# A change to a kernel

A Trainium2 kernel in raw Bass. Each change is traced through the code before it is run; then its result is given, and at the end why.

## The inputs

From the reference program:

~~~python
kernel_name = 'mk_audio_tower_d2_tok_audfeat512_r4_c8bde2'
~~~

The reference program's inputs, by name, type and shape:

~~~text
x: float32 [16, 750, 64]
L0_tok_W: float32 [128, 320]
L0_tok_b: float32 [128]
L0_tok_gamma: float32 [128]
L0_tok_beta: float32 [128]
L0_attn_Wg: float32 [384, 128]
L0_attn_bg: float32 [384]
L0_attn_Wlr: float32 [1, 128]
L0_attn_blr: float32 [1]
L0_attn_Wo: float32 [128, 128]
L0_attn_bo: float32 [128]
L0_ffn_gate_weight: float32 [128, 16]
L0_ffn_w1: float32 [16, 128, 128]
L0_ffn_b1: float32 [16, 128]
L0_ffn_w2: float32 [16, 128, 128]
L0_ffn_b2: float32 [16, 128]
L1_attn_video_embeds: float32 [64, 12, 128]
L1_attn_ln1_g: float32 [128]
L1_attn_ln1_b: float32 [128]
L1_attn_Wq: float32 [128, 128]
L1_attn_bq: float32 [128]
L1_attn_Wk: float32 [128, 128]
L1_attn_bk: float32 [128]
L1_attn_Wv: float32 [128, 128]
L1_attn_bv: float32 [128]
L1_attn_Wo: float32 [128, 128]
L1_attn_bo: float32 [128]
L1_attn_Wl: float32 [128, 128]
L1_attn_bl: float32 [128]
L1_attn_ln2_g: float32 [128]
L1_attn_ln2_b: float32 [128]
L1_attn_ln3_g: float32 [128]
L1_attn_ln3_b: float32 [128]
L1_ffn_gate_w: float32 [128, 8]
L1_ffn_gate_b: float32 [8]
L1_ffn_w1: float32 [8, 128, 256]
L1_ffn_b1: float32 [8, 256]
L1_ffn_w2: float32 [8, 256, 128]
L1_ffn_b2: float32 [8, 128]
~~~

## The kernel

This version passes the check below. Parts that the changes do not touch are left out, as marked.

~~~python
from contextlib import ExitStack
import numpy as np
import concourse.bass as bass
from concourse import mybir
ALU = mybir.AluOpType
ACT = mybir.ActivationFunctionType
F32 = mybir.dt.float32
BF16 = mybir.dt.bfloat16
AX_X = mybir.AxisListType.X
P = 128
B = 16
T_IN = 750
CTX = 5
T = T_IN - CTX + 1
C = 128
NC = 6
LAST = T - (NC - 1) * P
TP = NC * P
NCH = B * NC
PAIRS = B // 2
HALF_T = T // 2
EVEN = ((0, HALF_T + 1), (HALF_T + 1, HALF_T - 1))
GC = 3
# ... lines 24 to 28 left out
CAP = T // E0 * 2
# ... lines 30 to 42 left out
    def sb(name, shape, dt=F32):
        return stack.enter_context(nc.sbuf_tensor(name, shape, dt))
    def sem(name):
        taken.append(stack.enter_context(nc.semaphore(name)))
        return taken[-1]
# ... lines 48 to 52 left out
def conv_phase(nc, k):
    stack, sb, sem = phase_scope(nc, k)
    with stack:
# ... lines 56 to 73 left out
        with nc.Block() as block:
# ... lines 75 to 123 left out
            def _(act):
# ... lines 125 to 134 left out
                for b in range(B):
                    if b + 2 < B:
                        high(b + 2)
                    for half in range(2):
                        act.wait_ge(conv_ps, 2 * b + half + 1)
                        at, wide = EVEN[half]
                        nc.scalar.activation(yT[:, b, at:at + wide], k.ps[:, b % 2 * 2 + half, 0:wide], ACT.Relu,
                                             bias=k.conv_b[:, 0:1]).then_inc(conv_relu, 1)
                act.wait_ge(bn_chain, 1)
                nc.scalar.activation(bsc[:, 0:1], bmv[:, 1:2], ACT.Sqrt, bias=k.eps[:, 0:1]).then_inc(bn_sqrt, 1)
            @block.vector
            def _(dve):
# ... lines 147 to 169 left out
                dve.wait_ge(stats, 2 * B)
# ... lines 171 to 180 left out
        with nc.Block() as block:
# ... lines 182 to 188 left out
            def _(dve):
# ... lines 190 to 194 left out
                for b in range(B):
                    dve.wait_ge(tr_ps, b + 1)
                    nc.vector.tensor_scalar(yn[:, b % 2, 0:T], yT[:, b, :], bsc[:, 2:3], bsc[:, 3:4],
                                            ALU.mult, ALU.add).then_inc(yn_ready, 1)
# ... lines 199 to 202 left out
                dve.wait_ge(counted, B)
# ... lines 204 to 228 left out
def norm_phase(nc, k, tag, twice=False, shift=False):
    stack, sb, sem = phase_scope(nc, k)
    with stack:
# ... lines 232 to 236 left out
        with nc.Block() as block:
# ... lines 238 to 270 left out
            def _(act):
                act.wait_ge(chain, chain0 + 7)
                nc.scalar.activation(tmp[:, 2, :], tmp[:, 1, :], ACT.Sqrt, bias=k.eps[:, 0:1]).then_inc(rooted, 1)
                if twice:
                    act.wait_ge(chain, chain0 + 10)
                    nc.scalar.activation(tmp[:, 2, :], tmp[:, 3, :], ACT.Sqrt, bias=k.eps[:, 0:1]).then_inc(rooted, 1)
# ... lines 277 to 280 left out
class NormTranspose:
# ... lines 282 to 286 left out
    def norm(self, i, g, src):
# ... lines 288 to 321 left out
def delta_phase(nc, k):
    stack, sb, sem = phase_scope(nc, k)
    with stack:
# ... lines 325 to 391 left out
        with nc.Block() as block:
            @block.vector
            def _(dve):
                def norm(i, g):
# ... lines 396 to 402 left out
                def keys_values(i, q, m):
                    dve.wait_ge(kv_ps, i * 12 + (m + 1))
                    nc.vector.tensor_tensor(kvl[:, q, m, :], k.ps[:, front_bank(m % 4), 0:2 * C + 1],
                                            k.kvl_b[:, :], ALU.add).then_inc(kv_ready, 1)
# ... lines 407 to 475 left out
                def body(i, p, before_last, last_pair):
# ... lines 477 to 496 left out
                    for par in range(2):
                        dve.wait_ge(m_ps, i * 2 + (par + 1))
                        nc.vector.tensor_tensor(bb[:, par, :], k.ps[:, par * 4, 0:P], k.bo0[:, :],
                                                ALU.add).then_inc(bb_ready, 1)
                    dve.wait_ge(bb_ready, i * 2 + 2)
                    for g in range(4):
# ... lines 503 to 505 left out
                        nc.vector.tensor_tensor(yb[:, g], k.ps[:, par * 4 + g % 2, 0:GW].rearrange("p (c t) -> p c t", t=P),
                                                bc(bb[:, par, :], GC), ALU.add).then_inc(yb_ready, 1)
# ... lines 508 to 527 left out
                dve.wait_ge(counted, B)
            @block.gpsimd
            def _(pool):
# ... lines 531 to 542 left out
                def added(i):
                    for g in range(4):
                        b, c0 = i * 2 + g // 2, (g % 2) * GC
                        pool.wait_ge(yb_ready, i * 4 + (g + 5))
                        nc.gpsimd.tensor_tensor(k.h[:, b, c0:c0 + GC, :], k.h[:, b, c0:c0 + GC, :], yb[:, g],
                                                ALU.add).then_inc(h_ready, 1)
# ... lines 549 to 651 left out
            def _(pe):
                def front(i, q, kind, x):
                    bank = front_bank(x % 4)
                    if kind == "turn":
                        pe.wait_ge(normed, i * 4 + (x + 1))
                        if not isinstance(i, int) or i:
                            pe.wait_ge(near, i * 2)
                        for j in range(GC):
                            last = nc.tensor.transpose(k.ps[:, bank, j * P:(j + 1) * P], xl[:, x, j, :], k.ident[:, :])
                        last.then_inc(turned, 1)
                    elif kind == "keys":
                        if x < 4:
                            pe.wait_ge(moved, i * 4 + (x + 1))
                        else:
                            pe.wait_ge(kv_ready, i * 12 + (x - 3))
                        nc.tensor.matmul(k.ps[:, bank, 0:2 * C + 1], xT[:, q, x // NC, (x % NC) * P:(x % NC + 1) * P],
                                         k.wkvl[:, :], start=True, stop=True).then_inc(kv_ps, 1)
                    elif kind == "unit":
                        if x == 0:
                            pe.wait_ge(kv_ready, i * 12 + 12)
                        pe.wait_ge(kh_ready, i * 4 + (x + 1))
                        for j in range(GC):
                            last = nc.tensor.transpose(k.ps[:, bank, j * P:(j + 1) * P], kh[:, q, x * GC + j, :],
                                                       k.ident[:, :])
                        last.then_inc(kT_ps, 1)
                    else:
                        pe.wait_ge(kT_ready, i * 4 + (x + 1))
                        for j in range(GC):
                            kc = kT[:, q, x * GC + j, :]
                            last = nc.tensor.matmul(k.ps[:, bank, j * P:(j + 1) * P], kc, kc, start=True, stop=True)
                        last.then_inc(gram_ps, 1)
# ... lines 683 to 787 left out
class ExpertOrder:
    TILES = 2 * E0 * CAP // P
    BATCHES = 6
# ... lines 791 to 825 left out
    def front(self):
        out, batches = [], 0
        for e in range(E0 + 2):
            if e < E0:
                while batches < min(self.BATCHES, self.batches_for(e) + 1):
                    out.append(("gathered", batches))
                    batches += 1
                out.append(("hidden", e))
            if e >= 2:
                out.append(("output", e - 2))
        return out
    def units(self):
# ... lines 838 to 843 left out
        for p in range(PAIRS):
            front, done = self.front() if p + 1 < PAIRS else [], 0
# ... lines 846 to 862 left out
def expert_choice_phase(nc, k):
    stack, sb, sem = phase_scope(nc, k)
    with stack:
# ... lines 866 to 869 left out
        TILES = order.TILES
        HT = TILES * PAIRS // 2
# ... lines 872 to 883 left out
        HP = PAIRS // 2
# ... lines 885 to 887 left out
        places = sb("places", [P, rounds * 8], mybir.dt.uint32)
# ... lines 889 to 892 left out
        place = sb("place", [P, 2 * HT])
# ... lines 894 to 907 left out
        got = [sem(f"got{g}") for g in range(order.BATCHES)]
# ... lines 909 to 923 left out
        with nc.Block() as block:
# ... lines 925 to 948 left out
            def _(dve):
# ... lines 950 to 960 left out
                def softmax(hf):
# ... lines 962 to 964 left out
                    nc.vector.tensor_reduce(top, part, AX_X, ALU.max).then_inc(chain, 1)
# ... lines 966 to 969 left out
                    nc.vector.tensor_reduce(total, part, AX_X, ALU.add).then_inc(chain, 1)
# ... lines 971 to 978 left out
                def pick(hf, n):
# ... lines 980 to 987 left out
                    elif step == 1:
                        nc.vector.max_index(places[:, r * 8:(r + 1) * 8], best, AF[hf]).then_inc(picked, 1)
                    else:
                        nc.vector.match_replace(AF[hf], best, AF[hf], -1.0).then_inc(picked, 1)
                    if n == PICKS - 1:
                        dve.wait_ge(picked, (hf + 1) * PICKS)
                        nc.vector.tensor_copy(pack[:, hf, 0, :], places[:, :]).then_inc(packed, 1)
# ... lines 995 to 1003 left out
                for p, kind, x in units:
# ... lines 1005 to 1024 left out
                    elif kind == "added":
# ... lines 1026 to 1029 left out
                        if s == 0:
                            hh = k.h[:, b, 0:GC, :]
                            nc.vector.tensor_tensor(hh, hh, bank, ALU.add).then_inc(h_added, 1)
                        else:
                            hh = k.h[:, b, GC:NC - 1, :]
                            nc.vector.tensor_tensor(hh, hh, bank[:, 0:GC - 1, :], ALU.add)
                            hh = k.h[0:LAST, b, NC - 1, :]
                            nc.vector.tensor_tensor(hh, hh, bank[0:LAST, GC - 1, :], ALU.add).then_inc(h_added, 1)
# ... lines 1038 to 1041 left out
                dve.wait_ge(counted, 2 * B)
            @block.gpsimd
            def _(pool):
                def rows_of(hf):
# ... lines 1046 to 1048 left out
                    nc.gpsimd.tensor_tensor(rowf[:, :], place[:, hf * HT:(hf + 1) * HT],
                                            base[:, hf * HT:(hf + 1) * HT], ALU.add).then_inc(row_ready, 1)
# ... lines 1051 to 1053 left out
                for p in range(PAIRS):
# ... lines 1055 to 1058 left out
                    for g in range(order.BATCHES):
# ... lines 1060 to 1062 left out
                        for j, tile in enumerate(lows + highs):
                            col = column(p, tile)
                            nc.gpsimd.indirect_dma_start(
                                out=xg[:, 4 * g + j, :], out_offset=None, in_=k.xs,
                                in_offset=bass.IndirectOffsetOnAxis(ap=rowu[:, col:col + 1], axis=0),
                            ).then_inc(got[g], 16)
            @block.scalar
            def _(act):
                def normed(i, g):
                    act.wait_ge(nt.turned, (i - 1) * 4 + (g + 1))
                    act.wait_ge(kept[g], i * 16 * (1 + g % 2))
                    for j in range(GC):
                        at = chunk(i, g, j)
                        last = nc.scalar.activation(nt.xl[:, g, j, :], k.h[:, at // NC, at % NC, :], ACT.Identity,
                                                    bias=k.mean[:, at:at + 1], scale=k.rstd[:, at:at + 1])
                    last.then_inc(nt.normed, 1)
                def logits(i):
# ... lines 1080 to 1091 left out
                for i in range(PAIRS):
                    nt.scalar(act, i)
                    ahead = HP <= i + 1 < PAIRS
# ... lines 1095 to 1114 left out
                for p, kind, x in units:
# ... lines 1116 to 1125 left out
                    elif kind == "hidden":
# ... lines 1127 to 1130 left out
                        nc.scalar.activation(hid[:, n % 4, :], k.ps[:, 3, 0:EW],
                                             ACT.Gelu_apprx_tanh, bias=k.b1_0[:, x:x + 1]).then_inc(hid_ready, 1)
                    elif kind == "output":
# ... lines 1134 to 1139 left out
                        nc.scalar.activation(expert_major(p)[:, :, x * CAP:(x + 1) * CAP],
                                             k.ps[:, 4, 0:EW].rearrange(
                                                 "p (b n) -> p b n", b=2),
                                             ACT.Identity, bias=k.b2_0[:, x:x + 1]).then_inc(o_ready, 1)
# ... lines 1144 to 1161 left out
            def _(pe):
# ... lines 1163 to 1195 left out
                for p, kind, x in units:
                    if kind == "rows":
                        turn_rows(x)
                    elif kind == "gathered":
                        n = p * order.BATCHES + x
                        pe.wait_ge(got[x], 16 * order.count(x) * (p + 1))
# ... lines 1202 to 1261 left out
def video_phase(nc, k):
    stack, sb, sem = phase_scope(nc, k)
    with stack:
# ... lines 1265 to 1274 left out
        with nc.Block() as block:
# ... lines 1276 to 1282 left out
            def _(dve):
# ... lines 1284 to 1298 left out
                for s in range(3):
                    dve.wait_ge(v_ps, s + 1)
                    ps = k.ps[:, 4 + s, :].rearrange("p (v d) -> p v d", d=C)
                    nc.vector.tensor_tensor(k.Vd[:, s * 4:(s + 1) * 4, :], ps,
                                            k.bv[:, None, :].to_broadcast([P, 4, C]), ALU.add).then_inc(laid, 1)
# ... lines 1304 to 1307 left out
            def _(act):
                act.wait_ge(stats, 2 * NC)
                nc.scalar.activation(r1[:, :], mv[:, :, 1], ACT.Sqrt, bias=k.eps[:, 0:1]).then_inc(rooted, 1)
                act.wait_ge(vt_ps, 1)
                nc.scalar.activation(vT[:, :], k.psf[:, 0:NC * P], ACT.Identity, scale=k.g1[:, 0:1],
                                     bias=k.b1n[:, 0:1]).then_inc(vt_ready, 1)
# ... lines 1314 to 1329 left out
def attention_phase(nc, k):
    stack, sb, sem = phase_scope(nc, k)
    with stack:
# ... lines 1333 to 1357 left out
        def place(n, hd):
# ... lines 1359 to 1365 left out
        with nc.Block() as block:
            @block.vector
            def _(dve):
                nc.vector.tensor_scalar(bq8[:], k.bq[:, 0:1], 0.125, None, ALU.mult).then_inc(q_bias, 1)
                nc.vector.memset(one[:], 1.0).then_inc(q_bias, 1)
                for n in range(NCH + 7):
# ... lines 1372 to 1376 left out
                    if 0 <= w < NCH:
# ... lines 1378 to 1380 left out
                        nc.vector.tensor_reduce(den[:, w % 2, :], t2[:].rearrange("p v t -> p t v"), AX_X,
                                                ALU.add).then_inc(summed, 1)
# ... lines 1383 to 1393 left out
            def _(act):
                def norm(i, g):
# ... lines 1396 to 1401 left out
                def query(i, g, bank):
                    act.wait_ge(q_ps, i * 4 + g + 1)
                    nc.scalar.activation(qT[:, g // 2, (g % 2) * GW:(g % 2 + 1) * GW], k.ps[:, bank, 0:GW],
                                         ACT.Identity, scale=0.125, bias=bq8[:, 0:1]).then_inc(q_ready, 1)
# ... lines 1406 to 1443 left out
            def _(pool):
                for n in range(NCH):
# ... lines 1446 to 1449 left out
                    nc.gpsimd.tensor_tensor(t1[:], e[:, 0:6], e[:, 6:12], ALU.add).then_inc(tree, 1)
# ... lines 1451 to 1453 left out
                    nc.gpsimd.tensor_tensor(t2[:], t1[:, 0:3], t1[:, 3:6], ALU.add).then_inc(tree, 1)
            @block.tensor
            def _(pe):
# ... lines 1457 to 1465 left out
                for n in range(NCH + 5):
                    a = n - 4
                    logits, values = n < NCH, 0 <= a < NCH
# ... lines 1469 to 1474 left out
                    for v in range(FR):
                        if logits:
                            if v % FB == 0 and n >= 2:
                                pe.wait_ge(e_ready, 3 * (n - 2) + v // FB + 1)
                            for hd in range(2):
                                last = nc.tensor.matmul(
                                    lbanks(n)[place(n, hd), v, :], k.Kt[half(hd), v, :],
# ... lines 1482 to 1485 left out
                        if values:
                            for hd in range(2):
                                last = nc.tensor.matmul(
                                    k.ps[half(hd), 6, 0:P], k.Vd[place(a, hd), v, half(hd)],
                                    eb[place(a, hd), a % 4, v, :], start=(v == 0), stop=(v == FR - 1))
# ... lines 1491 to 1508 left out
                    if 0 <= o < NCH:
# ... lines 1510 to 1512 left out
                        elif before:
                            pe.wait_ge(q_ready, before[0] * 4 + before[1] + 1)
                        elif o:
                            pe.wait_ge(o_ready, o)
                        nc.tensor.matmul(k.ps[:, 7, 0:P], one[0:1, :], k.bo1[0:1, :], start=True, stop=False)
                        nc.tensor.matmul(k.ps[:, 7, 0:P], aT[:, o % 2, :], k.wo1[:, :],
# ... lines 1519 to 1535 stand in the diff
            G = first + s // 2
            if s % 2 == 0 and s // 2 + 1 < self.GROUPS:
                out.append(("tiles", G + 1))
            out.append(("hidden", 2 * first + s))
            out += ahead[s * len(ahead) // steps:(s + 1) * len(ahead) // steps]
            if s:
# ... lines 1542 to 1548 stand in the diff
def tail_phase(nc, k):
    stack, sb, sem = phase_scope(nc, k)
    with stack:
        I32, U32 = mybir.dt.int32, mybir.dt.uint32
        order = TailPlan()
        plan = order.all()
        TILES, GROUPS = order.TILES, order.GROUPS
        HALVES = 2 * GROUPS
        SENT = 16 * 2 * 2 * NC
# ... lines 1558 to 1564 left out
        mean, rstd = sb("t_mean", [P, 2, NC]), sb("t_rstd", [P, 2, NC])
        lg, l2, pr = (sb("t_" + x, [P, NC, E1]) for x in ("lg", "l2", "pr"))
# ... lines 1567 to 1573 stand in the diff
        zero = sb("t_zero", [P, P])
        steps = sb("t_steps", [P, 12 + 32 + 64])
# ... lines 1576 to 1578 left out
        need, ends, begins = (sb("t_" + x, [P, E1]) for x in ("need", "ends", "begins"))
        upto = sb("t_upto", [P, E1, E1])
# ... lines 1581 to 1591 stand in the diff
        ys = sb("t_ys", [P, 2, 4, C])
        w1_own = sb("t_w1_own", [P, 2, 2, 2 * P])
        yg = sb("t_yg", [P, 2, 2 * NC, C])
        limits, tile_no, below = steps[:, 0:12], steps[:, 12:12 + TILES], steps[:, 44:108]
# ... lines 1596 to 1598 left out
        x_ps, x_ready, lg_ps, lg_taken, apart, expd = (
            sem("t_" + x) for x in ("x_ps", "x_ready", "lg_ps", "lg_taken", "apart", "expd"))
        ranked, weighed, place_ps, place_taken, placed, owned = (
            sem("t_" + x) for x in ("ranked", "weighed", "place_ps", "place_taken", "placed", "owned"))
        w_ps, w_ready, b_ps, b_added = (sem("t_" + x) for x in ("w_ps", "w_ready", "b_ps", "b_added"))
        sent, got = sem("t_sent"), [sem("t_got0"), sem("t_got1")]
        tile_in = [sem(f"t_tile_in{r}") for r in range(3)]
        kept = [sem("t_kept0"), sem("t_kept1")]
        w1_ready = sem("t_w1_ready")
        tile_ps, tile_ready, h_ps, h_ready, y_ps, y_ready, combined, dv = (
            sem("t_" + x) for x in ("tile_ps", "tile_ready", "h_ps", "h_ready", "y_ps", "y_ready", "combined", "dv"))
# ... lines 1610 to 1618 left out
        with nc.Block() as block:
            @block.sync
            def _(sp):
# ... lines 1622 to 1625 left out
                for x in k.sorted_x:
                    sp.dma_start(x.rearrange("(r p) d -> p r d", p=P),
                                 zero[:, None, :].to_broadcast([P, TILES, P])).then_inc(blank, 16)
                def tiles_in(G):
                    p, g = divmod(G, GROUPS)
                    if g == 0:
                        sp.wait_ge(sent, SENT * (p + 1))
                    if G >= 3:
                        sp.wait_ge(tile_ps, G - 2)
                    t = order.tiles(g)
                    sp.dma_start(xs[:, G % 3, 0:len(t), :],
                                 k.sorted_x[p % 2][t[0] * P:(t[-1] + 1) * P, :].rearrange("(j p) d -> p j d", p=P)
                                 ).then_inc(tile_in[G % 3], 16)
                def result(b):
                    sp.wait_ge(combined, b + 1)
                    sp.dma_start(k.out[b, 0:T - LAST, :].rearrange("(c p) d -> p c d", p=P),
                                 k.h[:, b, 0:NC - 1, :]).then_inc(k.stored, 16)
                    sp.dma_start(k.out[b, T - LAST:T, :], k.h[0:LAST, b, NC - 1, :]).then_inc(k.stored, 16)
                for G in range(3):
                    tiles_in(G)
                for G in range(PAIRS * GROUPS):
                    p, g = divmod(G, GROUPS)
                    t = order.tiles(g)
                    sp.wait_ge(y_ready, G + 1)
                    if g == 0 and p >= 2:
                        for q in range(2):
                            sp.wait_ge(got[q], SENT // 2 * (p - 1))
                    sp.dma_start(k.sorted_y[p % 2][t[0] * P:(t[-1] + 1) * P, :].rearrange("(j p) d -> p j d", p=P),
# ... lines 1654 to 1664 stand in the diff
                def shift(b):
                    for g in range(2):
                        hh = k.h[:, b, halves(g), :]
                        last = nc.gpsimd.tensor_tensor(hh, hh, bc(k.b3n), ALU.add)
                    last.then_inc(shifted, 1)
                def send(p):
                    pool.wait_ge(placed, p + 1)
                    pool.wait_ge(normed_x, 4 * (p + 1))
                    if p >= 2:
                        for r in range(3):
                            pool.wait_ge(tile_in[r], 16 * ((GROUPS * (p - 1) - r + 2) // 3))
                    for m in range(2 * NC):
                        n = rows(m % NC)
# ... lines 1678 to 1691 stand in the diff
                        pool.wait_ge(kept[r], 16 * (GROUPS // 2) * (p + 1))
                    if p:
                        pool.wait_ge(combined, 2 * p)
                nc.gpsimd.memset(zero[:], 0.0).then_inc(made, 1)
                nc.gpsimd.memset(wt[:], 0.0).then_inc(made, 1)
                nc.gpsimd.memset(both[:], 0.0).then_inc(made, 1)
# ... lines 1698 to 1714 stand in the diff
            def _(dve):
                n = [0]
# ... lines 1717 to 1720 left out
                def linear_sum(b):
                    for g in range(2):
                        dve.wait_ge(lin_ps, 2 * b + g + 1)
                        nc.vector.tensor_tensor(ol[:, b % 2, halves(g), :], group(k.ps[:, g, 0:GW]), bc(k.bl),
                                                ALU.add).then_inc(summed, 1)
# ... lines 1726 to 1729 left out
                def variance(b, w):
                    me, ve, mo, vo = (stats[:, w, :, x] for x in (1, 2, 4, 5))
                    nc.vector.tensor_tensor(nv[:, 0, :], me, mo, ALU.add)
                    nc.vector.tensor_tensor(nv[:, 1, :], me, mo, ALU.subtract)
                    link(nc.vector.tensor_tensor(nv[:, 2, :], ve, vo, ALU.add))
                    nc.vector.tensor_scalar(mean[:, w, :], nv[:, 0, :], 0.5, None, ALU.mult)
                    nc.vector.tensor_tensor(nv[:, 3, :], nv[:, 1, :], nv[:, 1, :], ALU.mult)
                    link(nc.vector.tensor_scalar(nv[:, 2, :], nv[:, 2, :], 1.0 / C, EPS, ALU.mult, ALU.add))
                    nc.vector.scalar_tensor_tensor(out=nv[:, 1, :], in0=nv[:, 3, :], scalar=0.25, in1=nv[:, 2, :],
                                                   op0=ALU.mult, op1=ALU.add).then_inc(varied, 1)
                    dve.wait_ge(rooted, 2 * b + w + 1)
                def norm_sum(b):
# ... lines 1742 to 1748 left out
                    for c in range(NC):
                        x = k.h[:, b, c, :]
                        last = nc.vector.scalar_tensor_tensor(out=x, in0=ol[:, b % 2, c, :], scalar=rstd[:, 0, c:c + 1],
                                                              in1=x, op0=ALU.mult, op1=ALU.add)
                    last.then_inc(added, 1)
                    dve.wait_ge(added, b + 1)
                def norm_tokens(b):
                    for c in range(NC):
                        last = nc.vector.bn_stats(stats[:, 1, c, :], k.h[:, b, c, :])
                    link(last)
                    variance(b, 1)
                    if b % 2 == 0 and b >= 4:
                        dve.wait_ge(sent, SENT * (b // 2 - 1))
                    for c in range(NC):
                        last = nc.vector.tensor_scalar(xl[b % 4][:, c, :], k.h[:, b, c, :], mean[:, 1, c:c + 1],
                                                       rstd[:, 1, c:c + 1], ALU.subtract, ALU.mult)
                        if c % GC == GC - 1:
                            last.then_inc(normed_x, 1)
# ... lines 1767 to 1769 left out
                def rank(b):
# ... lines 1771 to 1773 left out
                    nc.vector.tensor_tensor(lg[:], k.ps[:, 0, 0:NC * E1].rearrange("p (c e) -> p c e", e=E1),
                                            k.gate_b[:, None, :].to_broadcast([P, NC, E1]), ALU.add).then_inc(lg_taken, 1)
                    dve.wait_ge(lg_taken, b + 1)
                    for src, one, top in ((lg, oh0, mx[:, 0, :]), (l2, oh1, mx[:, 1, :])):
                        link(nc.vector.tensor_reduce(top, src[:], AX_X, ALU.max))
                        link(nc.vector.tensor_tensor(pr[:], src[:], wide(top), ALU.is_equal))
                        link(nc.vector.tensor_tensor(pr[:], pr[:], prio, ALU.mult))
                        link(nc.vector.tensor_reduce(pm[:, q, :], pr[:], AX_X, ALU.max))
                        link(nc.vector.tensor_tensor(one, prio, wide(pm[:, q, :]), ALU.is_equal))
                        if src is lg:
                            link(nc.vector.scalar_tensor_tensor(out=l2[:], in0=oh0, scalar=-3.0e38, in1=lg[:],
                                                                op0=ALU.mult, op1=ALU.add))
                    nc.vector.tensor_tensor(both[:, q * NC:(q + 1) * NC, :], oh0, oh1, ALU.add).then_inc(ranked, 1)
                    nc.vector.tensor_tensor(pm[:, q, :], mx[:, 1, :], mx[:, 0, :], ALU.subtract).then_inc(apart, 1)
# ... lines 1788 to 1794 stand in the diff
                    link(nc.vector.tensor_tensor(g1, ex[:, q, :], g0, ALU.mult))
                    link(nc.vector.tensor_tensor(l2[:], oh1, wide(g1), ALU.mult))
                    link(nc.vector.tensor_tensor(pr[:], oh0, wide(g0), ALU.mult))
                    nc.vector.tensor_tensor(wt[:, q, 0:NC * E1].rearrange("p (c e) -> p c e", e=E1), l2[:], pr[:],
                                            ALU.add).then_inc(weighed, 1)
                def places(p):
                    counts = k.ps[:, 1, 0:(2 * NC + 1) * E1].rearrange("p (c e) -> p c e", e=E1)
                    dve.wait_ge(place_ps, p + 1)
                    link(nc.vector.tensor_tensor(above[:], counts[:, 2 * NC, :, None].to_broadcast([P, E1, 12]),
                                                 limits[:, None, :].to_broadcast([P, E1, 12]), ALU.is_gt))
                    link(nc.vector.tensor_reduce(need[:], above[:], AX_X, ALU.add))
                    link(nc.vector.tensor_tensor(upto[:], below.rearrange("p (a b) -> p a b", b=E1),
                                                 need[:, None, :].to_broadcast([P, E1, E1]), ALU.mult))
                    link(nc.vector.tensor_reduce(ends[:], upto[:], AX_X, ALU.add))
                    link(nc.vector.tensor_tensor(begins[:], ends[:], need[:], ALU.subtract))
                    nc.vector.scalar_tensor_tensor(out=spot[:], in0=begins[:, None, :].to_broadcast([P, 2 * NC, E1]),
                                                   scalar=float(P), in1=counts[:, 0:2 * NC, :],
                                                   op0=ALU.mult, op1=ALU.add).then_inc(place_taken, 1)
                    dve.wait_ge(place_taken, p + 1)
                    for j in range(2):
# ... lines 1815 to 1833 stand in the diff
                def bias(b):
                    for g in range(2):
                        hh = k.h[:, b, halves(g), :]
                        dve.wait_ge(b_ps, 2 * b + g + 1)
                        nc.vector.tensor_tensor(hh, hh, group(k.ps[:, g, 0:GW]), ALU.add).then_inc(b_added, 1)
                def combine(b):
                    p, q = divmod(b, 2)
                    dve.wait_ge(got[q], SENT // 2 * (p + 1))
                    dve.wait_ge(b_added, 2 * b + 2)
                    for j in range(2):
                        for c in range(NC):
# ... lines 1845 to 1851 stand in the diff
                    last.then_inc(combined, 1)
# ... lines 1853 to 1861 stand in the diff
                        norm_tokens(b)
                        norm_sum(b + 1)
                        rank(b)
# ... lines 1865 to 1879 stand in the diff
                dve.wait_ge(combined, B)
            @block.scalar
            def _(act):
                def norm_out(b):
                    if b >= 2:
                        act.wait_ge(added, b - 1)
                    for c in range(NC):
                        at = b * NC + c
                        last = nc.scalar.activation(ol[:, b % 2, c, :], k.big[:, b, c, :], ACT.Identity,
                                                    bias=k.mean[:, at:at + 1], scale=k.rstd[:, at:at + 1])
                        if c % GC == GC - 1:
                            last.then_inc(normed_o, 1)
                def own_weights(x):
                    p, s = divmod(x, HALVES)
                    act.wait_ge(owned, p + 1)
# ... lines 1895 to 1901 stand in the diff
                nc.scalar.preload_act_table_set("natural_log_exp_and_others")
                norm_out(0)
                norm_out(1)
                for kind, x in plan:
                    if kind == "turn_o":
                        for g in range(2):
                            act.wait_ge(o_ps, 2 * x + g + 1)
                            nc.scalar.activation(oT[:, g, :], k.ps[:, g, 0:GW], ACT.Identity, scale=k.g2c[:, 0:1],
                                                 bias=k.b2c[:, 0:1]).then_inc(o_ready, 1)
                    elif kind == "turn_x":
# ... lines 1912 to 1917 stand in the diff
                        nc.scalar.activation(root[:, :], nv[:, 1, :], ACT.Ln).then_inc(logged, 1)
                        act.wait_ge(logged, 2 * x + w + 1)
                        nc.scalar.activation(rstd[:, w, :], root[:, :], ACT.Exp, scale=-0.5).then_inc(rooted, 1)
                    elif kind == "gate":
                        act.wait_ge(apart, x + 1)
                        nc.scalar.activation(ex[:, x % 2, :], pm[:, x % 2, :], ACT.Exp).then_inc(expd, 1)
                    elif kind == "wT":
                        act.wait_ge(w_ps, x + 1)
                        nc.scalar.activation(wT[:], k.ps[0:NC * E1, 0, 0:P], ACT.Copy).then_inc(w_ready, 1)
                    elif kind == "tiles":
                        n = len(order.tiles(x % GROUPS)) * P
                        act.wait_ge(tile_ps, x + 1)
# ... lines 1930 to 1940 stand in the diff
                            own_weights(x)
# ... lines 1942 to 1946 left out
                        for j, t in enumerate(order.tiles(s // 2, s % 2)):
# ... lines 1948 to 1954 stand in the diff
                        n = len(order.tiles(G % GROUPS))
# ... lines 1956 to 1962 left out
            def _(pe):
# ... lines 1964 to 1966 left out
                for kind, x in plan:
                    q = x % 2
                    if kind == "turn_o":
                        for g in range(2):
# ... lines 1971 to 1973 left out
                            elif x:
# ... lines 1975 to 1979 left out
                    elif kind == "lin":
# ... lines 1981 to 1986 left out
                    elif kind == "turn_x":
                        for g in range(2):
# ... lines 1989 to 1991 left out
                            elif g == 0:
# ... lines 1993 to 2019 left out
                    elif kind == "wT":
# ... lines 2021 to 2025 left out
                    elif kind == "bias":
                        pe.wait_ge(w_ready, x + 1)
                        for g in range(2):
# ... lines 2029 to 2032 left out
                            nc.tensor.matmul(k.ps[:, g, 0:GW], wT[:, :], b2[:, g * GW:(g + 1) * GW],
                                             start=True, stop=True).then_inc(b_ps, 1)
                    elif kind == "tiles":
# ... lines 2036 to 2038 left out
                        for j, _ in enumerate(order.tiles(x % GROUPS)):
# ... lines 2040 to 2042 left out
                    elif kind == "hidden":
                        p, s = divmod(x, HALVES)
# ... lines 2045 to 2058 left out
                    elif kind == "output":
                        p, s = divmod(x, HALVES)
                        G = x // 2
                        pe.wait_ge(h_ready, x + 1)
# ... lines 2063 to 2069 stand in the diff
                                last = nc.tensor.matmul(k.ps[:, 6 + G % 2, None, at:at + C], hid[:, x % 2, j, f, :],
                                                        w2[:, f, bass.ds(e, 1), :], start=(f == 0), stop=(f == 1))
                        last.then_inc(y_ps, 1)
def audio_tower(nc, a, out):
    k = Ctx()
    with ExitStack() as ctx:
        def sb(name, shape, dt=F32):
            return ctx.enter_context(nc.sbuf_tensor(name, shape, dt))
# ... lines 2078 to 2081 left out
        k.h = sb("h", [P, B, NC, C])
# ... lines 2083 to 2139 left out
        k.g1 = col("g1", "L1_attn_ln1_g")
# ... lines 2141 to 2237 left out
~~~

## The check

Each version is built for the chip and then run in the instruction-level simulator with its race detector on. The run must end, and the outputs must be finite and agree with the reference within bounds. A version can fail by a data race, a semaphore race, a deadlock, NaN or inf, wrong values, a read of memory that it has not written, or a refusal by the build. The simulator fills memory that was never written with NaN and refuses most reads of bytes that still belong to an earlier tile.

## Change 1, to the kernel above

~~~diff
--- before.py
+++ after.py
@@ -1519,17 +1519,17 @@
                                          start=False, stop=True).then_inc(o_ps, 1)
 class TailPlan:
     FRONT = (("turn_o", 0), ("lin", 0), ("root0", 0), ("turn_o", 1), ("lin", 1), ("root1", 0), ("turn_x", 0),
-             ("root0", 1), ("logits", 0), ("root1", 1), ("turn_x", 1), ("gate", 0), ("logits", 1), ("places", 0),
-             ("gate", 1), ("wT", 0), ("bias", 0), ("wT", 1), ("bias", 1))
+             ("root0", 1), ("logits", 0), ("norm", 2), ("root1", 1), ("turn_x", 1), ("gate", 0), ("norm", 3),
+             ("logits", 1), ("places", 0), ("gate", 1), ("wT", 0), ("bias", 0), ("wT", 1), ("bias", 1))
     TILES = (2 * 2 * T + E1 * (P - 1)) // P
     GROUPS = -(-TILES // 4)
     def tiles(self, g, a=None):
         first, last = (4 * g, 4 * g + 4) if a is None else (4 * g + 2 * a, 4 * g + 2 * a + 2)
         return range(first, min(last, self.TILES))
     def front(self, p):
-        return [(kind, 2 * p + q) for kind, q in self.FRONT]
+        return [(kind, 2 * p + q) for kind, q in self.FRONT if 2 * p + q < B]
     def experts(self, p):
-        out, ahead = [], self.front(p + 1) if p + 1 < PAIRS else []
+        out, ahead = [], self.front(p + 2) if p + 2 < PAIRS else []
         first, steps = p * self.GROUPS, 2 * self.GROUPS
         out.append(("tiles", first))
         for s in range(steps):
@@ -1542,7 +1542,7 @@
                 out.append(("output", 2 * first + s - 1))
         return out + [("output", 2 * first + steps - 1)]
     def all(self):
-        out = self.front(0)
+        out = self.front(0) + self.front(1)
         for p in range(PAIRS):
             out += self.experts(p)
         return out
@@ -1567,7 +1567,7 @@
         oh = sb("t_oh", [P, 2, 2 * NC, E1])
         both = sb("t_both", [P, 2 * NC + 1, E1])
         mx, pm, ex = sb("t_mx", [P, 2, NC]), sb("t_pm", [P, 2, NC]), sb("t_ex", [P, 2, NC])
-        gt = sb("t_gt", [P, 3, 2, 2 * NC])
+        gt = sb("t_gt", [P, 4, 2, 2 * NC])
         wt = sb("t_wt", [P, 2, P])
         root = sb("t_root", [P, NC])
         wT = sb("t_wT", [NC * E1, P])
@@ -1581,11 +1581,11 @@
         spot = sb("t_spot", [P, 2 * NC, E1])
         spots = sb("t_spots", [P, 2, 2 * NC, E1])
         placef = sb("t_placef", [P, 2, 2 * NC])
-        place = sb("t_place", [P, 3, 2, 2 * NC], U32)
+        place = sb("t_place", [P, 4, 2, 2 * NC], U32)
         past = sb("t_past", [P, TILES, E1])
         owner = sb("t_owner", [P, TILES])
-        ids = sb("t_ids", [P, 3, 32], I32)
-        b1 = sb("t_b1", [P, 3, 2, 32])
+        ids = sb("t_ids", [P, 4, 32], I32)
+        b1 = sb("t_b1", [P, 4, 2, 32])
         xs = sb("t_xs", [P, 3, 4, C])
         xsT = room[1][:, 0:8 * P].rearrange("p (r t) -> p r t", r=2)
         hid = room[1][:, 8 * P:16 * P].rearrange("p (r j f t) -> p r j f t", r=2, j=2, f=2)
@@ -1654,11 +1654,11 @@
                                  ys[:, G % 2, 0:len(t), :]).then_inc(kept[G % 2], 16)
                     if G + 3 < PAIRS * GROUPS:
                         tiles_in(G + 3)
-                    if p and g == GROUPS - 4:
+                    if p >= 2 and g == GROUPS // 2:
                         for q in range(2):
-                            result(2 * (p - 1) + q)
-                for q in range(2):
-                    result(2 * (PAIRS - 1) + q)
+                            result(2 * (p - 2) + q)
+                for b in range(B - 4, B):
+                    result(b)
                 sp.wait_ge(k.stored, 32 * B)
             @block.gpsimd
             def _(pool):
@@ -1678,14 +1678,14 @@
                         for j in range(2):
                             nc.gpsimd.indirect_dma_start(
                                 out=k.sorted_x[p % 2], in_=xl[2 * (p % 2) + m // NC][0:n, m % NC, :], in_offset=None,
-                                out_offset=bass.IndirectOffsetOnAxis(ap=place[0:n, p % 3, j, m:m + 1], axis=0),
+                                out_offset=bass.IndirectOffsetOnAxis(ap=place[0:n, p % 4, j, m:m + 1], axis=0),
                             ).then_inc(sent, 16)
                 def fetch(p, these):
                     for m, j in these:
                         n = rows(m % NC)
                         nc.gpsimd.indirect_dma_start(
                             out=yg[0:n, j, m, :], out_offset=None, in_=k.sorted_y[p % 2],
-                            in_offset=bass.IndirectOffsetOnAxis(ap=place[0:n, p % 3, j, m:m + 1], axis=0),
+                            in_offset=bass.IndirectOffsetOnAxis(ap=place[0:n, p % 4, j, m:m + 1], axis=0),
                         ).then_inc(got[m // NC], 16)
                 def fetch_ready(p):
                     for r in range(2):
@@ -1698,17 +1698,18 @@
                 nc.gpsimd.memset(onesq[:], 1.0).then_inc(made, 1)
                 pool.wait_ge(made, 4)
                 every = [(m, j) for m in range(2 * NC) for j in range(2)]
-                for b in range(2):
+                for b in range(6):
                     shift(b)
                 pool.wait_ge(blank, 32)
-                for p in range(-1, PAIRS):
+                send(0)
+                for p in range(PAIRS):
+                    if p + 1 < PAIRS:
+                        send(p + 1)
                     if p >= 1:
                         fetch_ready(p - 1)
                         fetch(p - 1, every)
-                    for b in range(2 * (p + 2), min(2 * (p + 3), B)):
+                    for b in range(2 * (p + 3), min(2 * (p + 4), B)):
                         shift(b)
-                    if p + 1 < PAIRS:
-                        send(p + 1)
                 fetch_ready(PAIRS - 1)
                 fetch(PAIRS - 1, every)
             @block.vector
@@ -1788,7 +1789,7 @@
                 def weigh(b):
                     p, q = divmod(b, 2)
                     oh0, oh1 = (oh[:, j, q * NC:(q + 1) * NC, :] for j in range(2))
-                    g0, g1 = (gt[:, p % 3, j, q * NC:(q + 1) * NC] for j in range(2))
+                    g0, g1 = (gt[:, p % 4, j, q * NC:(q + 1) * NC] for j in range(2))
                     dve.wait_ge(expd, b + 1)
                     link(nc.vector.tensor_scalar(pm[:, q, :], ex[:, q, :], 1.0, None, ALU.add))
                     link(nc.vector.reciprocal(g0, pm[:, q, :]))
@@ -1815,19 +1816,19 @@
                         last = nc.vector.tensor_tensor(spots[:, j], oh[:, j], spot[:], ALU.mult)
                     link(last)
                     link(nc.vector.tensor_reduce(placef[:], spots[:], AX_X, ALU.add))
-                    nc.vector.tensor_copy(place[:, p % 3], placef[:]).then_inc(placed, 1)
+                    nc.vector.tensor_copy(place[:, p % 4], placef[:]).then_inc(placed, 1)
                     link(nc.vector.tensor_tensor(past[:], tile_no[:, :, None].to_broadcast([P, TILES, E1]),
                                                  ends[:, None, :].to_broadcast([P, TILES, E1]), ALU.is_ge))
                     link(nc.vector.tensor_reduce(owner[:], past[:], AX_X, ALU.add))
                     link(nc.vector.tensor_scalar(owner[:], owner[:], float(E1 - 1), None, ALU.min))
-                    nc.vector.tensor_copy(ids[:, p % 3, 0:TILES], owner[:])
+                    nc.vector.tensor_copy(ids[:, p % 4, 0:TILES], owner[:])
                     for f in range(2):
                         link(nc.vector.tensor_tensor(past[:], owner[:, :, None].to_broadcast([P, TILES, E1]),
                                                      tile_no[:, None, 0:E1].to_broadcast([P, TILES, E1]), ALU.is_equal))
                         link(nc.vector.tensor_tensor(past[:], past[:],
                                                      k.b1_1[:].rearrange("p (e f) -> p f e", f=2)[:, f, None, :]
                                                      .to_broadcast([P, TILES, E1]), ALU.mult))
-                        last = nc.vector.tensor_reduce(b1[:, p % 3, f, 0:TILES], past[:], AX_X, ALU.add)
+                        last = nc.vector.tensor_reduce(b1[:, p % 4, f, 0:TILES], past[:], AX_X, ALU.add)
                         if f == 0:
                             link(last)
                     last.then_inc(owned, 1)
@@ -1845,7 +1846,7 @@
                             m = rows(c)
                             hh = k.h[0:m, b, c, :]
                             last = nc.vector.scalar_tensor_tensor(
-                                out=hh, in0=yg[0:m, j, q * NC + c, :], scalar=gt[0:m, p % 3, j, q * NC + c:q * NC + c + 1],
+                                out=hh, in0=yg[0:m, j, q * NC + c, :], scalar=gt[0:m, p % 4, j, q * NC + c:q * NC + c + 1],
                                 in1=hh, op0=ALU.mult, op1=ALU.add)
                         if j == 0:
                             link(last)
@@ -1853,9 +1854,9 @@
                 nc.vector.tensor_tensor(wl1[:], k.wl[:], k.ident[:], ALU.add).then_inc(wl_ready, 1)
                 dve.wait_ge(made, 4)
                 dve.wait_ge(consts, 32)
-                for p in range(-1, PAIRS):
-                    if p + 1 < PAIRS:
-                        b = 2 * (p + 1)
+                for p in range(-2, PAIRS):
+                    b = 2 * (p + 2)
+                    if b < B:
                         linear_sum(b)
                         norm_sum(b)
                         linear_sum(b + 1)
@@ -1865,15 +1866,15 @@
                         norm_tokens(b + 1)
                         weigh(b)
                         rank(b + 1)
-                        places(p + 1)
+                        places(p + 2)
                         weigh(b + 1)
                     if p >= 1:
                         combine(2 * (p - 1))
-                    if p + 1 < PAIRS:
+                    if b < B:
                         bias(b)
                     if p >= 1:
                         combine(2 * (p - 1) + 1)
-                    if p + 1 < PAIRS:
+                    if b < B:
                         bias(b + 1)
                 for q in range(2):
                     combine(2 * (PAIRS - 1) + q)
@@ -1895,7 +1896,7 @@
                     if x >= 2:
                         act.wait_ge(h_ps, x - 1)
                     for j, t in enumerate(order.tiles(s // 2, s % 2)):
-                        e = nc.values_load(ids[0:1, p % 3, t:t + 1], engines=[mybir.EngineType.Activation], min_val=0,
+                        e = nc.values_load(ids[0:1, p % 4, t:t + 1], engines=[mybir.EngineType.Activation], min_val=0,
                                            max_val=E1 - 1)
                         last = nc.scalar.activation(w1_own[:, x % 2, j, None, :], w1[:, bass.ds(e, 1), :], ACT.Copy)
                     last.then_inc(w1_ready, 1)
@@ -1912,6 +1913,8 @@
                         for g in range(2):
                             act.wait_ge(x_ps, 2 * x + g + 1)
                             nc.scalar.activation(xT[:, g, :], k.ps[:, g, 0:GW], ACT.Copy).then_inc(x_ready, 1)
+                    elif kind == "norm":
+                        norm_out(x)
                     elif kind in ("root0", "root1"):
                         w = int(kind[-1])
                         act.wait_ge(varied, 2 * x + w + 1)
@@ -1930,11 +1933,6 @@
                         if x >= 2:
                             act.wait_ge(h_ps, 2 * (x - 1))
                         nc.scalar.activation(xsT[:, x % 2, 0:n], k.ps[:, 2 + x % 2, 0:n], ACT.Copy).then_inc(tile_ready, 1)
-                        p, g = divmod(x, GROUPS)
-                        if g == 0 and p + 2 < PAIRS + 1 and p + 1 < PAIRS:
-                            norm_out(2 * (p + 1))
-                        if g == 1 and p + 1 < PAIRS:
-                            norm_out(2 * (p + 1) + 1)
                     elif kind == "hidden":
                         p, s = divmod(x, HALVES)
                         if s == 0:
@@ -1948,7 +1946,7 @@
                             for f in range(2):
                                 last = nc.scalar.activation(hid[:, x % 2, j, f, :],
                                                             k.ps[:, 4 + x % 2, (2 * j + f) * P:(2 * j + f + 1) * P],
-                                                            ACT.Relu, bias=b1[:, p % 3, f, t:t + 1])
+                                                            ACT.Relu, bias=b1[:, p % 4, f, t:t + 1])
                         last.then_inc(h_ready, 1)
                     elif kind == "output" and x % 2:
                         G = x // 2
@@ -2063,7 +2061,7 @@
                         if s % 2 == 0 and G >= 2:
                             pe.wait_ge(y_ready, G - 1)
                         for j, t in enumerate(order.tiles(s // 2, s % 2)):
-                            e = nc.values_load(ids[0:1, p % 3, t:t + 1], engines=[mybir.EngineType.PE], min_val=0,
+                            e = nc.values_load(ids[0:1, p % 4, t:t + 1], engines=[mybir.EngineType.PE], min_val=0,
                                                max_val=E1 - 1)
                             at = (2 * (x % 2) + j) * P
                             for f in range(2):
~~~

### Trace

1. Hunks, in order.
   - `FRONT` gains `("norm", 2)` and `("norm", 3)`, and `front` filters `2 * p + q < B`. `experts(p)` now interleaves `front(p + 2)`, and `all` starts with `front(0) + front(1)`.
   - `gt`, `place`, `ids` and `b1` go from 3 to 4 slots, indexed `p % 4`.
   - SP stores results at `p >= 2 and g == GROUPS // 2`, then the last four.
   - Pool shifts six `b` first, calls `send(0)`, then per `p` does `send(p + 1)`, fetch, shift.
   - DVE runs `range(-2, PAIRS)` with `b = 2 * (p + 2)`.
   - ACT calls `norm_out` from kind `"norm"` instead of from `"tiles"`.
   - Semaphores affected include `sent`, `tile_in`, `placed`, `normed_x`, `got`, `kept`, `combined`, `added`.

2. Is every `norm_out` still issued once? ACT calls 0 and 1 up front. `front(0)` gives 2 and 3, and `front(6)` gives 14 and 15. `front(7)` would give 16 and 17, which the filter drops. For `b = 2` the guard is `added >= 1`, and DVE runs `norm_sum(0)` before the `norm_sum(1)` variance that ACT serves as `root0 1`. For `b = 3` it is `added >= 2`, which `norm_sum(1)` meets before `rank(0)`. PE's last printed branch is `elif kind == "output"`, so kind `"norm"` reaches no printed instruction there. Its hidden branches test other names.

3. Are four slots enough? DVE trip `p` writes pair `p + 2`, whose slot is that of pair `p - 2`. In trip `p - 1`, `combine(2 * (p - 2))` and its partner waited on `got[0]` and `got[1]` at `SENT // 2 * (p - 1)`. Those follow fetch `p - 2`, which follows `kept` for all stores of pair `p - 2`, and those follow `y_ready`. So `place`, `gt`, `ids` and `b1` of pair `p - 2` have been read. At `p = 2`, pair 4 enters slot 0 after `got >= 192`, pair 0's count. The slots hold.

4. Can the new order deadlock? At trip `p`, DVE needs shift of pair `p + 2`, issued by Pool in trip `p - 1` after fetch `p - 2`.
   - That fetch needs `kept` of pair `p - 2` and `combined >= 2 * (p - 2)`, the latter reached in DVE trip `p - 2`.
   - For `p = 1`, shifts 6 and 7 are in Pool trip 0. For `p = 0`, shifts 4 and 5 are in the first six.
   - `combine(2 * (p - 1))` precedes `bias(2 * (p + 2))`; it needs experts `p - 1`, which PE finished before entering `experts(p)`.
   - SP's `result` in pair `p` needs `combined >= 2 * (p - 1)`, reached in DVE trip `p - 1`, whose front work lies in `experts(p - 1)`.
   - On the last trips, `b < B` stops fronts after pair 7, and the tail combines pair 7.
   
   No cycle appears in printed lines.

5. Is `sorted_x` protected from overwrite? With 8 experts `TILES` would be 31 and `GROUPS` 8, assuming `E1 = 8`, which matches `E1` sums over 64 `below` columns. `send(2)` waits for `tile_in` at 16 * (3, 3, 2), which is eight loads. That covers pair 0. `xl` is also covered: `norm_tokens(4)` waits `sent >= SENT * 1` before reusing pair 0's tiles, provided that this count means pair 0.

6. Does that count mean pair 0? `SENT = 16 * 2 * 2 * NC` is 384: 24 indirect DMAs of 16, all with `.then_inc(sent, 16)`. Before the change, `send(1)` waited `placed >= 2`. `places(1)` needed PE's front of pair 1, placed in `experts(0)` after `("tiles", 0)`. PE's tile work follows the load behind `tiles_in(0)`, which waited `sent >= 384`. So `send(0)` had landed before any DMA of `send(1)` was issued. The front's position in the plan carried that order (PE's `tile_in` wait itself is in left-out lines).

7. After the change PE runs `front(0) + front(1)` before any `"tiles"`. `placed` reaches 2 and `normed_x` reaches 8 in DVE trip -1. In that trip `b = 2`, so `if b % 2 == 0 and b >= 4` skips the `sent` wait. Pool runs `send(0)` and then, with `p = 0`, `send(1)`:
   - `pool.wait_ge(placed, 2)` and `pool.wait_ge(normed_x, 8)` say nothing about DMA completion;
   - `if p >= 2` skips the `tile_in` waits, since the argument is 1;
   - no `wait_ge(sent, ...)` is printed on Pool, and `send` is printed whole.

   So up to 48 DMAs can be in flight on `sent` at once.

8. Which waits suffer? SP's `tiles_in(0)` does `sp.wait_ge(sent, SENT * (p + 1))`, that is 384. Some increments of `send(1)` may replace late ones of `send(0)`. The DMA page of the Trainium skill states this case: two DMAs in flight on one semaphore let a later transfer's early engine completions fill the earlier one's threshold. It also says nothing orders DMAs across engines, so issue order on Pool's queue does not rescue the count. SP could then load `k.sorted_x[0]` with rows still unwritten. `norm_tokens(4)` waiting 384 could likewise overwrite `xl[0]` while `send(0)` reads it.

9. Does it recur? `send(p + 1)` needs pair `p + 1` placed, whose front is in `experts(p - 1)`, gated by `send(p - 1)` only. For `send(2)`, `tile_in` covers pair 0's loads, not `send(1)`'s completion. In the middle trips, too, adjacent sends may overlap. For the last, `send(7)` can overlap `send(6)` the same way.

10. Other counts: `got[q]` stays separated, since fetch `p` waits `combined >= 2 * p`, after the earlier `got` waits. `tile_in[r]` stays separated through `tile_ps`. `kept` is incremented only by unchanged store lines. The space added is one slot of small arrays, a few hundred bytes per partition; the total cannot be formed from printed lines.

11. Weighing: the slots, plan coverage and wait graph hold. The lost order between consecutive sends on `sent` is structural: the 384 thresholds can be met by different increments. The resulting read of `sorted_x` is the data race behind it, but the semaphore itself is met first. The forecast is a semaphore race on `sent`; a pass would need the check to treat Pool's DMAs as completing in issue order.

Verdict before the run: it fails with a semaphore race (chance of passing: 17 in 100).

### Result

The version failed with a semaphore race.

~~~text
SemaphoreRace: Pool (I-22461) increments semaphore 108:t_sent from 384 to 400 and is not ordered after SP (I-22042)'s wait for it >= 384, which can be met by Pool (I-22387) (incremented it to 16), Pool (I-22390) (incremented it to 32), Pool (I-22393) (incremented it to 48), Pool (I-22396) (incremented it to 64), Pool (I-22399) (incremented it to 80), Pool (I-22402) (incremented it to 96), Pool (I-22405) (incremented it to 112), Pool (I-22408) (incremented it to 128), Pool (I-22411) (incremented it to 144), Pool (I-22414) (incremented it to 160), Pool (I-22417) (incremented it to 176), Pool (I-22420) (incremented it to 192), Pool (I-22423) (incremented it to 208), Pool (I-22426) (incremented it to 224), Pool (I-22429) (incremented it to 240), Pool (I-22432) (incremented it to 256), Pool (I-22435) (incremented it to 272), Pool (I-22438) (incremented it to 288), Pool (I-22441) (incremented 
~~~

## Trying a fix

Steps 7 to 9 find this: SP's `wait_ge` for `t_sent` at 384 is `tiles_in(0)`, and Pool's 384 to 400 belongs to `send(1)`; the message is cut afterwards. Each `send(p)` must start after `sent` reaches `SENT * p`; one wait inside `send` serves every pair and both waiters.

~~~diff
--- before.py
+++ after.py
@@ -1671,4 +1671,6 @@
                     pool.wait_ge(placed, p + 1)
                     pool.wait_ge(normed_x, 4 * (p + 1))
+                    if p:
+                        pool.wait_ge(sent, SENT * p)
                     if p >= 2:
                         for r in range(3):
~~~

Every increment of `send(p)` now follows all increments that the waits at `SENT * p` on SP and DVE count. The new wait needs only DMAs that Pool has already issued, so it adds no cycle, and it takes no space. The remaining risk is a second fault that the first hid, such as a data race on a buffer declared in left-out lines; the printed counts for `got`, `tile_in` and `kept` hold. Chance of passing: 87 in 100.

The patched version passed the check.

The run confirms that this wait orders consecutive `send` calls under the check; the patched version was not run on a chip. It cures the fault and keeps the plan and four slots, but gives up overlap between the scatters of adjacent pairs on Pool's queue. The try's "must start" holds only while one semaphore serves every `send`: a semaphore per parity of `p`, with both waits rewritten, would also separate the counts.

## Why change 1 failed

The rule is the Trainium skill's DMA page: transfers in flight that share a semaphore can fill each other's threshold, and nothing orders DMAs across engines. Before the change ACT called `norm_out(2)` only after `act.wait_ge(tile_ps, x + 1)`, which held pair 1's front, and so `send(1)`, behind the first group of pair 0's tiles; PE's own wait on the load and the waits on `normed_o` are in left-out lines. On a chip SP could load rows of `sorted_x[0]` not yet scattered (not run).

The trace in hindsight. The forecast of the trace was right, and steps 6 to 8 decided it. Step 2's sentence on PE's hidden branches rests on left-out lines. Step 8's `xl[0]` overwrite has the same root, and the same Pool wait closes it, since DVE waits on the same counts. The pass of the patched version, which keeps the four slots and the new plan, supports steps 2 to 4 in the simulator.

To carry over. When a plan change lets a stage run one item further ahead, check each semaphore shared by DMAs of consecutive items: find what ordered the next item's increments after the wait for the previous item's count, or after the increments which that wait counts, and whether the move removed it.
